# A change to a kernel

A Trainium2 kernel in raw Bass. Each change is traced through the code before it is run; then its result is given, and at the end why.

## The inputs

From the reference program:

~~~python
kernel_name = 'mk_macaron_d1_jaxref_r4_c71fda'
_drawn_inputs = setup_inputs
def setup_inputs(seed: int=0):
    np.random.seed(seed)
    _w = jnp.asarray
    def _L0_attn_setup():
        import jax, jax.numpy as jnp
        import numpy as np
        D_MODEL = 256
        key = jax.random.key(seed)
        kx, kq, kk, kv, ko = jax.random.split(key, 5)
        s = 1.0 / np.sqrt(D_MODEL)
        return {'x': jax.random.normal(kx, (4, 1024, D_MODEL), dtype=jnp.float32), 'W_q': jax.random.normal(kq, (D_MODEL, D_MODEL), dtype=jnp.float32) * s, 'W_k': jax.random.normal(kk, (D_MODEL, D_MODEL), dtype=jnp.float32) * s, 'W_v': jax.random.normal(kv, (D_MODEL, D_MODEL), dtype=jnp.float32) * s, 'W_o': jax.random.normal(ko, (D_MODEL, D_MODEL), dtype=jnp.float32) * s}
    _L0_attn_in = _L0_attn_setup()
    def _L0_ffn_setup():
        import jax, jax.numpy as jnp
        import numpy as np
        B, S, H, FF, E = (4, 1024, 256, 1024, 8)
        EPS = 1e-05
        key = jax.random.key(seed)
        ks = jax.random.split(key, 8)
        std = 0.02
        return {'x': jax.random.normal(ks[0], (B, S, H), jnp.float32), 'norm_weight': jnp.ones((H,), jnp.float32), 'router_w': jax.random.normal(ks[1], (E, H), jnp.float32) * std, 'router_b': jnp.zeros((E,), jnp.float32), 'fc1_w': jax.random.normal(ks[2], (E, FF, H), jnp.float32) * std, 'fc1_b': jnp.zeros((E, FF), jnp.float32), 'fc2_w': jax.random.normal(ks[3], (E, H, FF), jnp.float32) * std, 'fc2_b': jnp.zeros((E, H), jnp.float32)}
    _L0_ffn_in = _L0_ffn_setup()
    _d = {'L0_attn_x': _L0_attn_in['x'], 'L0_attn_W_q': _L0_attn_in['W_q'], 'L0_attn_W_k': _L0_attn_in['W_k'], 'L0_attn_W_v': _L0_attn_in['W_v'], 'L0_attn_W_o': _L0_attn_in['W_o'], 'L0_ffn_norm_weight': _L0_ffn_in['norm_weight'], 'L0_ffn_router_w': _L0_ffn_in['router_w'], 'L0_ffn_router_b': _L0_ffn_in['router_b'], 'L0_ffn_fc1_w': _L0_ffn_in['fc1_w'], 'L0_ffn_fc1_b': _L0_ffn_in['fc1_b'], 'L0_ffn_fc2_w': _L0_ffn_in['fc2_w'], 'L0_ffn_fc2_b': _L0_ffn_in['fc2_b']}
    _x0 = _d['L0_attn_x']
    _d['L0_attn_x'] = jax.random.normal(jax.random.fold_in(jax.random.key(seed), 1), (32, 512, 256), dtype=_x0.dtype)
    del _x0
    return _d
def setup_inputs(seed=0):
    import zlib
    import numpy as np
    out = dict(_drawn_inputs(seed))
    spreads = {'L0_ffn_norm_weight': (1.0, 0.2),
     'L0_ffn_router_b': (0.0, 0.525),
     'L0_ffn_fc1_b': (0.0, 0.276),
     'L0_ffn_fc2_b': (0.0, 0.1)}
    factors = {}
    for name, (base, spread) in spreads.items():
        noise = np.random.default_rng([zlib.crc32(name.encode()), seed]).standard_normal(out[name].shape)
        drawn = base * np.exp(spread * noise) if base else spread * noise
        out[name] = jnp.asarray(drawn.astype(out[name].dtype))
    for name, factor in factors.items():
        out[name] = (out[name] * factor).astype(out[name].dtype)
    return out
~~~

## The kernel

This version passes the check below. Parts that the changes do not touch are left out, as marked.

~~~python
from contextlib import ExitStack
import concourse.bass as bass
from concourse import mybir
from concourse.alu_op_type import AluOpType as ALU
F32 = mybir.dt.float32
F16 = mybir.dt.float16
BF16 = mybir.dt.bfloat16
I32 = mybir.dt.int32
U32 = mybir.dt.uint32
U8 = mybir.dt.uint8
ACT = mybir.ActivationFunctionType
AX = mybir.AxisListType
class Steps:
    def __init__(self, engine, sem):
        self.engine, self.sem, self.n = engine, sem, 0
    def done(self, instruction):
# ... lines 17 to 20 left out
    def link(self, instruction):
        self.done(instruction)
        self.sync()
def repeat(engine, steps, body, count, last=None, once=None):
# ... lines 25 to 37 left out
def wait(engine, sem, value):
    if not isinstance(value, int) or value > 0:
        engine.wait_ge(sem, value)
def macaron(nc, x, wq, wk, wv, wo_t, norm_w, router_t, router_b, fc1_t, fc1_b, fc2_t, fc2_b, out):
    P = 128
    B, S, D = x.shape
    T = B * S
# ... lines 45 to 47 left out
    KD = D // P
    KF = FF // P
    TG = S // P
    NG = T // S
    NC = CAP // S
# ... lines 53 to 58 left out
    SCORE = 1.0 / (D ** 0.5 * WS)
# ... lines 60 to 66 left out
    RING = 4
# ... lines 68 to 72 left out
    x1_d = nc.dram_tensor("x1_d", [T, D], F32).ap()
    z_d = nc.dram_tensor("z_d", [T, D], F32).ap()
    gate_d = nc.dram_tensor("gate_d", [NE * T, 1], F32).ap()
    def group(d, g):
        return d.rearrange("(g j p) d -> g p j d", p=P, j=TG)[g]
    ctx = ExitStack()
    with ctx:
        def sb(name, shape, dt, stack=ctx):
            return stack.enter_context(nc.sbuf_tensor(name, shape, dt))
        def sem(name):
            return ctx.enter_context(nc.semaphore(name))
# ... lines 84 to 87 left out
        ones_h = sb("ones_h", [P, P], F16)
        before = sb("before", [P, P], F32)
# ... lines 90 to 92 left out
        slot_row = sb("slot_row", [P, SLOTS * P], F16)
# ... lines 94 to 110 left out
        rw_h = sb("rw_h", [P, KD, NE], F16)
        rw_l = sb("rw_l", [P, KD, NE], F16)
        g_h = sb("g_h", [P, KD, D], F16)
        g_l = sb("g_l", [P, KD, D], F16)
        m_h = sb("m_h", [P, KD, D], F16)
        m_l = sb("m_l", [P, KD, D], F16)
        logits = sb("logits", [P, NT, NE], F32)
        mv = sb("mv", [P, RING, TG, 2], F32)
        bst = sb("bst", [P, RING, TG, 6], F32)
        nt = sb("nt", [P, 7, RING, TG], F32)
        zs = sb("zs", [P, RING, TG], F32)
        zb = sb("zb", [P, RING, TG], F32)
        ffn = ExitStack()
        w1_st = sb("w1_st", [P, KD, FF], F32, ffn)
        w2_st = sb("w2_st", [P, KF, D], F32, ffn)
        b2_st = sb("b2_st", [P, D], F32, ffn)
        w1_h = sb("w1_h", [P, 2, KD, FF], F16, ffn)
        w1_l = sb("w1_l", [P, 2, KD, FF], F16, ffn)
        w2_h = sb("w2_h", [P, 2, KF, D], F16, ffn)
        w2_l = sb("w2_l", [P, 2, KF, D], F16, ffn)
        b2_h = sb("b2_h", [P, D], F16, ffn)
        b2_l = sb("b2_l", [P, D], F16, ffn)
        b2_r = sb("b2_r", [P, 2, D], F16, ffn)
# ... lines 134 to 136 left out
        counts = sb("counts", [P, NE, P], F16, ffn)
        counts_now = sb("counts_now", [P, P], F16, ffn)
        first = sb("first", [P, NE, 1], F32, ffn)
        last_of = sb("last_of", [P, NE, 1], F32, ffn)
        tile_of = sb("tile_of", [P, SLOTS * P], F16, ffn)
        below = sb("below", [P, SLOTS * P], F16, ffn)
        seen = sb("seen", [P, NC, P], F16, ffn)
# ... lines 144 to 149 left out
        xe = sb("xe", [P, 2, TG, D], F32, shared)
        xt_h = sb("xt_h", [P, 2, KD, S], F16, shared)
        xt_l = sb("xt_l", [P, 2, KD, S], F16, shared)
        hf = sb("hf", [P, HF, S], F32, shared)
        hid_h = sb("hid_h", [P, 2, KF, S], F16, shared)
        hid_l = sb("hid_l", [P, 2, KF, S], F16, shared)
        ys = sb("ys", [P, 2, TG, D], F32, shared)
# ... lines 157 to 181 left out
        keys = [sb("key_1", [P, NE * P], F16, rout), sb("key_2", [P, NE * P], F16, rout)]
        byte = sb("byte", [P, 2, NE * P], F16, rout)
        thr_m = sb("thr_m", [P, P], F32, rout)
        rout.close()
        ffn.close()
        att = ExitStack()
        wst = sb("wst", [P, 4, KD, D], F32, att)
        xin = sb("xin", [P, WIDE, TG, D], F32, att)
        zz = sb("zz", [P, 2, TG, D], F32, att)
        zt_h = sb("zt_h", [P, 2, KD, S], F16, att)
        zt_l = sb("zt_l", [P, 2, KD, S], F16, att)
        u_h = sb("u_h", [P, KD, S], F16, att)
        u_l = sb("u_l", [P, KD, S], F16, att)
        v_h = sb("v_h", [P, TG, D], F16, att)
        v_l = sb("v_l", [P, TG, D], F16, att)
        pr = sb("pr", [P, TG, S], F32, att)
        pt_h = sb("pt_h", [P, 2, S], F16, att)
# ... lines 199 to 206 stand in the diff
        rinv = sb("rinv", [P, TG], F32, att)
        att.close()
        ps = [ctx.enter_context(nc.psum_tensor(f"ps{i}", [P, 2, 512], F32)) for i in range(4)]
        def bank(i):
            return ps[i // 2][:, i % 2, :]
        s_phase = sem("s_phase")
        s_pool, s_dve, s_act = sem("s_pool"), sem("s_dve"), sem("s_act")
        s_const, s_small, s_split = sem("s_const"), sem("s_small"), sem("s_split")
        s_wst = sem("s_wst")
        s_gm, s_gmh = sem("s_gm"), sem("s_gmh")
        s_in = [sem(f"s_in{i}") for i in range(WIDE)]
        s_mv, s_scale, s_z = sem("s_mv"), sem("s_scale"), sem("s_z")
        s_zst = [sem("s_zst0"), sem("s_zst1")]
        s_x2st = [sem("s_x2st0"), sem("s_x2st1")]
        s_tp, s_th, s_tl = sem("s_tp"), sem("s_th"), sem("s_tl")
        s_lg, s_lge = sem("s_lg"), sem("s_lge")
# ... lines 223 to 227 left out
        s_gate, s_gate_d = sem("s_gate"), sem("s_gate_d")
        s_weight = [sem(f"s_weight{c}") for c in range(NC)]
        s_bytes = sem("s_bytes")
        s_exp, s_pt, s_route, s_prr, s_cnt, s_tot = (sem(n) for n in ("s_exp", "s_pt", "s_route", "s_prr", "s_cnt", "s_tot"))
        s_w1d, s_w2d, s_b2d = sem("s_w1d"), sem("s_w2d"), sem("s_b2d")
        s_w1h, s_w1, s_w2h, s_w2 = sem("s_w1h"), sem("s_w1"), sem("s_w2h"), sem("s_w2")
        s_xe = [sem("s_xe0"), sem("s_xe1")]
        s_sc = [sem("s_sc0"), sem("s_sc1")]
        s_xt, s_xth, s_xtl = sem("s_xt"), sem("s_xth"), sem("s_xtl")
        s_h, s_gelu, s_hh, s_hl = sem("s_h"), sem("s_gelu"), sem("s_hh"), sem("s_hl")
        s_y, s_ys = sem("s_y"), sem("s_ys")
        s_tiles, s_pick, s_seen = sem("s_tiles"), sem("s_pick"), sem("s_seen")
        s_idx, s_b2 = sem("s_idx"), sem("s_b2")
        s_s, s_max, s_prob = sem("s_s"), sem("s_max"), sem("s_prob")
        s_ptp, s_pth, s_ptl = sem("s_ptp"), sem("s_pth"), sem("s_ptl")
# ... lines 243 to 249 stand in the diff
            return not isinstance(g, int) or 0 <= g < NG
        def turns(engine, turn, steps=None):
            for c in range(RING):
                n0 = steps.n if steps else 0
                turn(c, c)
            per = steps.n - n0 if steps else 0
            with engine.Fori(1, NG // RING) as i:
                for u in range(RING):
                    if steps:
                        steps.n = i * (RING * per) + (n0 + (u - RING + 1) * per)
                    turn(RING * i + u, u)
            if steps:
                steps.n = n0 + per * (NG - RING + 1)
            for c in range(NG, NG + RING):
                turn(c, c % RING)
        def flat(t):
            return t.rearrange("p a b -> p (a b)")
# ... lines 267 to 272 left out
        def _(sp):
            steps = Steps(sp, None)
            for dst, src in ((nw[:, :], norm_w), (rb[:, :], router_b.rearrange("(a e) -> a e", a=1).broadcast_to([P, NE])),
                             (b1[:, :, :], fc1_b),
                             (rw[:, :, :], router_t.rearrange("(k p) e -> p k e", p=P))):
                sp.dma_start(dst, src).then_inc(s_small, 16)
            def attention_weights():
                for dst, src in ((wst[:, 0], wq.rearrange("(k p) e -> p k e", p=P)),
# ... lines 281 to 283 left out
                    sp.dma_start(dst, src).then_inc(s_wst, 16)
            def scan_turns(i):
                for u in range(WIDE):
                    g = WIDE * i + u
                    wait(sp, s_z, g - WIDE + 1)
                    sp.dma_start(xin[:, u], group(xf, g)).then_inc(s_in[u], 16)
                    if on(g - LEAD):
                        z_out(g - LEAD, (u - LEAD) % 2)
            def z_out(g, v):
                sp.wait_ge(s_z, g + 1)
                sp.dma_start(group(z_d, g), zz[:, v]).then_inc(s_zst[v], 16)
            repeat(sp, steps, scan_turns, NG // WIDE, once=attention_weights)
            for g in range(NG - LEAD, NG):
                z_out(g, g % 2)
            sp.dma_start(x1_d.rearrange("(a b) d -> a (b d)", b=8), xf.rearrange("(a b) d -> a (b d)", b=8)).then_inc(s_copy, 16)
            for u in range(2):
                sp.wait_ge(s_zst[u], 16 * (NG // 2))
            stage_end(sp, 1)
            def ffn_loads(layer):
                for e in range(NE):
                    E = e + layer * NE
                    wait(sp, s_w1, KD * E)
                    sp.dma_start(w1_st[:, :, :], fc1_t[e].rearrange("(k p) f -> p k f", p=P)).then_inc(s_w1d, 16)
                    wait(sp, s_w2, 4 * E)
                    wait(sp, s_b2, E)
                    sp.dma_start(w2_st[:, :, :], fc2_t[e].rearrange("(k p) d -> p k d", p=P)).then_inc(s_w2d, 16)
                    sp.dma_start(b2_st[:, :], fc2_b[e].rearrange("(a d) -> a d", a=1).broadcast_to([P, D])).then_inc(s_b2d, 16)
                    if e == 0:
                        sp.wait_ge(s_gate, layer + 1)
# ... lines 313 to 329 stand in the diff
                sp.wait_ge(s_zst[u], 16 * NG)
            stage_end(sp, 3)
            ffn_loads(1)
            stage_end(sp, 4)
        @block.gpsimd
        def _(pool):
            steps = Steps(pool, s_pool)
            pool.memset(ident[:, :], 0.0)
            pool.memset(ident_b[:, :], 0.0)
            pool.memset(causal[:, :], 0.0)
            pool.memset(ones[:, :], 1.0)
            pool.memset(ones_h[:, :], 1.0)
            pool.memset(before[:, :], 1.0)
            pool.memset(minus_half[:, :, :], -0.5)
            pool.memset(minus_one[:, :, :], -1.0)
            pool.memset(eps[:, :, :], EPS)
# ... lines 346 to 366 left out
            def row_factors(at, n):
                m, v = mv[:, at:at + n, :, 0], mv[:, at:at + n, :, 1]
                a, r, q, q2, c, r2, minus_m = (nt[:, k, at:at + n, :] for k in range(7))
                steps.done(pool.tensor_tensor(minus_m, m, minus_one[:, 0:n, :], ALU.mult))
# ... lines 371 to 378 left out
            def scan_turns(i):
                for w in range(WIDE // 2):
                    pool.wait_ge(s_mv, (WIDE // 2) * i + (w + 1))
                    wait(pool, s_z, WIDE * i + 2 * (w - 1))
                    row_factors(2 * w % RING, 2).then_inc(s_scale, 1)
            repeat(pool, steps, scan_turns, NG // WIDE)
# ... lines 385 to 427 left out
                gather(N0 + 1)
                gates(layer)
                pool.wait_ge(s_gate_d, 16 * (layer + 1))
                weights(N0)
                weights(N0 + 1)
                pool.wait_ge(s_copy, 16)
                for m in range(LAST + 1):
                    if m + 2 < LAST:
                        gather(N0 + m + 2)
                        weights(N0 + m + 2)
                    if m >= 1:
                        scatter(N0 + m - 1)
                for u in range(2):
                    pool.wait_ge(s_sc[u], 16 * TG * (NC // 2) * NE * (layer + 1))
            gate_sums(0)
# ... lines 443 to 453 stand in the diff
                    row_factors(1, 1).then_inc(s_scale2, 1)
            turns(pool, att_turn, steps)
            stage_end(pool, 3)
            gate_sums(1)
            ffn_rows(1, z_d, outf)
            stage_end(pool, 4)
        @block.scalar
        def _(act):
            steps = Steps(act, s_act)
            def copy(dst, src, **kw):
                return act.activation(dst, src, ACT.Copy, **kw)
            act.wait_ge(s_small, 16 * 4)
            steps.link(copy(nws[:, :], nw[:, :], scale=WS))
            for k in range(KD):
                steps.link(copy(rws[:, k, :], rw[:, k, :], scale=nws[:, k:k + 1]))
                steps.link(copy(rw_h[:, k, :], rws[:, k, :]))
            copy(nbias[:, 0:1], nws[:, 0:1]).then_inc(s_split, 1)
            def attention_weights():
                act.wait_ge(s_gm, 1)
                for n, dst in enumerate((g_h, m_h)):
                    for k in range(KD):
                        last = copy(dst[:, k, :], bank(4 + n)[:, k * D:(k + 1) * D], scale=WS)
                last.then_inc(s_gmh, 1)
            def th(g, u):
                for k in range(KD):
                    act.wait_ge(s_tp, KD * g + (k + 1))
                    if k == 0:
                        wait(act, s_lg, g - 1)
                    copy(zt_h[:, u, k, :], ps[u][:, k, :]).then_inc(s_th, 1)
            def normalise(dst, src, at):
                for t in range(TG):
                    last = act.activation(dst[:, t, :], src[:, t, :], ACT.Identity, bias=zb[:, at, t:t + 1], scale=zs[:, at, t:t + 1])
                return last
            def scan_turns(i):
                for w in range(WIDE // 2):
                    act.wait_ge(s_scale, (WIDE // 2) * i + (w + 1))
                    for v in range(2):
                        g = WIDE * i + (2 * w + v)
                        wait(act, s_tp, KD * (g - 1))
                        wait(act, s_zst[v], 8 * WIDE * i + 16 * w)
                        normalise(zz[:, v], xin[:, 2 * w + v], (2 * w + v) % RING).then_inc(s_z, 1)
                        if on(g - 1):
                            th(g - 1, (v - 1) % 2)
            repeat(act, steps, scan_turns, NG // WIDE, once=attention_weights)
            th(NG - 1, (NG - 1) % 2)
            stage_end(act, 1)
            def route(layer):
# ... lines 501 to 503 left out
                octets = flat(ps[1][:, :, :]).bitcast(U8).rearrange("p (n four) -> p n four", four=4)
                for k in range(2):
                    last = copy(byte[:, k, :], octets[:, :, 1 - k])
                last.then_inc(s_bytes, 1)
                act.wait_ge(s_pt, 2 * layer + 2)
                copy(flat(p_r[:, :, :]), flat(ps[0][:, :, :])).then_inc(s_prr, 1)
                act.wait_ge(s_above, layer + 1)
                for e in range(NE):
                    last = copy(above_out[:, e, :], above[:, e, :], accum_out=per_expert[:, ABOVE, e:e + 1])
                last.then_inc(s_nabove, 1)
            def ffn(layer):
                N0, E0 = layer * NC * NE, layer * NE
                LAST = NC * NE
                def xt_hi(n):
                    wait(act, s_h, KF * (n - 1))
                    for k in range(KD):
                        act.wait_ge(s_xt, KD * n + (k + 1))
                        copy(xt_h[:, n % 2, k, :], ps[0][:, k, :]).then_inc(s_xth, 1)
                def gelu(n, f):
# ... lines 523 to 530 left out
                    copy(hid_h[:, n % 2, f, :], hf[:, f % HF, :], scale=HS).then_inc(s_hh, 1)
                def w1_hi(E, k):
# ... lines 533 to 535 left out
                    copy(w1_h[:, E % 2, k, :], w1_st[:, k, :], scale=nws[:, k:k + 1]).then_inc(s_w1h, 1)
                def w2_hi(E, h):
# ... lines 538 to 541 left out
                    copy(w2_h[:, E % 2, part, :], w2_st[:, part, :], scale=WS).then_inc(s_w2h, 1)
                def y_out(n, t):
# ... lines 544 to 549 left out
                    copy(ys[:, n % 2, t, :], bank(4 + t % 2)[:, 0:D], scale=weight[:, E % 2, k:k + 1]).then_inc(s_ys, 1)
# ... lines 551 to 575 left out
            def hi_halves(ready, n, dst, done, b=4):
                for k in range(KD):
                    act.wait_ge(ready, KD * n + (k + 1))
                    copy(dst[:, k * S:(k + 1) * S], bank(b + k)).then_inc(done, 1)
            def pth(a, q):
                act.wait_ge(s_ptp, TG * a + (q + 1))
                wait(act, s_o, TG * a + (q - 1))
                copy(pt_h[:, q % 2, 0:P * (q + 1)], bank(6 + q % 2)[:, 0:P * (q + 1)]).then_inc(s_pth, 1)
            def att_turn(c, u):
                f, a, r = c - 1, c - 2, c - 3
                if on(a):
                    for q in range(TG):
                        act.wait_ge(s_max, TG * a + (q + 1))
                        wait(act, s_ptp, TG * (a - 1) + (q + 1))
                        if q == 0:
                            wait(act, s_x2, TG * (a - 1))
                        act.activation(pr[:, q, 0:P * (q + 1)], bank(q)[:, 0:P * (q + 1)], ACT.Exp,
                                       bias=nbias[:, q:q + 1], scale=SCORE, accum_out=rsum[:, u % 2, q:q + 1]).then_inc(s_prob, 1)
# ... lines 594 to 621 stand in the diff
            ffn(1)
            stage_end(act, 4)
        @block.vector
        def _(dve):
            steps = Steps(dve, s_dve)
            link = steps.link
            def bc_j(ap):
                return ap.unsqueeze(2).broadcast_to([P, NE, P])
            dve.wait_ge(s_const, 1)
            dve.wait_ge(s_split, 1)
            link(dve.tensor_scalar(apart[:, :], apart[:, :], NE - 1, None, ALU.bitwise_and))
            link(dve.tensor_scalar(same_expert[:, :], apart[:, :], 0.0, None, ALU.is_equal))
            for k in range(KD):
                link(dve.tensor_tensor(rw_l[:, k, :], rws[:, k, :], rw_h[:, k, :], ALU.subtract))
            def attention_weights():
                dve.wait_ge(s_gmh, 1)
                for n, (lo, hi) in enumerate(((g_l, g_h), (m_l, m_h))):
                    for k in range(KD):
                        dve.scalar_tensor_tensor(lo[:, k, :], bank(4 + n)[:, k * D:(k + 1) * D], WS, hi[:, k, :], ALU.mult, ALU.subtract)
            def stats(src, turn):
                for t in range(TG):
                    steps.done(dve.bn_stats(bst[:, turn, t, :], src[:, t, :]))
# ... lines 644 to 648 left out
            def tl(g, u):
                for k in range(KD):
                    dve.wait_ge(s_th, KD * g + (k + 1))
                    dve.tensor_tensor(zt_l[:, u, k, :], ps[u][:, k, :], zt_h[:, u, k, :], ALU.subtract).then_inc(s_tl, 1)
            def group_logits(g, b, earlier=0):
                dve.wait_ge(s_lg, g + (earlier + 1))
                dve.scalar_tensor_tensor(logits[:, bass.ds(g * TG, TG), :], bank(b)[:, 0:TG * NE].rearrange("p (t e) -> p t e", t=TG), 1.0 / WS,
                                         rb[:, :].unsqueeze(1).broadcast_to([P, TG, NE]), ALU.mult, ALU.add).then_inc(s_lge, 1)
            def scan_turns(i):
                for w in range(WIDE // 2):
                    g = WIDE * i + 2 * w
                    wait(dve, s_scale, (WIDE // 2) * i + (w - 1))
                    for v in range(2):
                        dve.wait_ge(s_in[2 * w + v], 16 * i + 16)
                        last = stats(xin[:, 2 * w + v], (2 * w + v) % RING)
# ... lines 664 to 669 left out
            repeat(dve, steps, scan_turns, NG // WIDE)
            attention_weights()
            for g in range(NG, NG + 6):
                group_logits(g - 6, 6 + g % 2)
                if g < NG + 4:
                    tl(g - 4, g % 2)
            stage_end(dve, 1)
            def route(layer):
# ... lines 678 to 681 left out
                dve.wait_ge(s_lge, NG * (layer + 1))
                link(dve.tensor_reduce(mx, by_tile, AX.X, ALU.max))
                dve.tensor_tensor(by_tile, by_tile, over_e(mx), ALU.subtract).then_inc(s_route, 1)
# ... lines 685 to 689 left out
                p_top = flat(ps[1][:, :, :]).bitcast(BF16).rearrange("p (n two) -> p n two", two=2)[:, :, 1]
# ... lines 691 to 694 left out
                for part in range(3):
# ... lines 696 to 698 left out
                    steps.done(dve.tensor_scalar(steps3[:, :], one_two_three[:, :], step, None, ALU.mult))
# ... lines 700 to 703 left out
                    for i in range(ROUNDS[part]):
# ... lines 705 to 709 left out
                        if i > 0:
                            steps.sync()
                            steps.done(dve.tensor_scalar(unit[:, :], unit[:, :], 0.25, None, ALU.mult))
# ... lines 713 to 720 left out
                        steps.done(dve.scalar_tensor_tensor(found_f[:, :], unit[:, 0:1], passed[:, :], found_f[:, :], ALU.mult, ALU.add))
# ... lines 722 to 743 left out
                link(dve.tensor_tensor_scan(flat(scan[:, :, :]), flat(equal[:, :, :]), flat(equal[:, :, :]), 0.0, ALU.add, ALU.bypass))
                link(dve.memset(prev[:, 0:1], 0.0))
                link(dve.tensor_copy(prev[:, 1:NE], scan[:, 0:NE - 1, P - 1]))
                dve.tensor_tensor(n_equal, scan[:, :, P - 1], prev, ALU.subtract).then_inc(s_aux, 1)
                wait_tr(layer, 1)
                link(dve.tensor_scalar(need, bank(5)[:, P:P + NE], -1.0, float(CAP), ALU.mult, ALU.add))
                link(dve.tensor_tensor(lim, need, bank(5)[:, P + NE:P + 2 * NE], ALU.subtract))
# ... lines 751 to 755 left out
                link(dve.tensor_tensor_scan(flat(scan[:, :, :]), flat(mask[:, :, :]), flat(mask[:, :, :]), 0.0, ALU.add, ALU.bypass))
                link(dve.tensor_copy(prev[:, 1:NE], scan[:, 0:NE - 1, P - 1]))
                dve.tensor_tensor(n_mask, scan[:, :, P - 1], prev, ALU.subtract).then_inc(s_aux, 1)
                wait_tr(layer, 2)
                steps.done(dve.tensor_copy(first[:, :, 0], bank(5)[:, P + 2 * NE:P + 3 * NE]))
                steps.done(dve.tensor_tensor(last_of[:, :, 0], bank(5)[:, P + 2 * NE:P + 3 * NE], n_mask, ALU.add))
                link(dve.tensor_tensor(base, bank(5)[:, P + 2 * NE:P + 3 * NE], prev, ALU.subtract))
# ... lines 763 to 771 left out
            def tiles(e, E):
                wait(dve, s_pick, NC * E)
                steps.done(dve.tensor_copy(counts_now[:, :], counts[:, e, :]))
                steps.done(dve.tensor_scalar(tile_of[:, :], slot_row[:, :], first[:, e, :], None, ALU.is_ge))
                link(dve.tensor_scalar(below[:, :], slot_row[:, :], last_of[:, e, :], None, ALU.is_lt))
                dve.tensor_tensor(tile_of[:, :], tile_of[:, :], below[:, :], ALU.mult).then_inc(s_tiles, 1)
            def count_slots(E, q):
                dve.wait_ge(s_pick, NC * E + q + 1)
                for j in range(SLOTS // NC):
                    k = q * (SLOTS // NC) + j
                    steps.done(dve.tensor_scalar(seen[:, j, 0:P - 1], bank(6)[:, j * P:j * P + P - 1], slot_id[:, k:k + 1], 0.0,
# ... lines 783 to 795 left out
            def ffn(layer):
                N0, E0 = layer * NC * NE, layer * NE
                LAST = NC * NE
                def xt_lo(n):
                    for k in range(KD):
                        dve.wait_ge(s_xth, KD * n + (k + 1))
                        dve.tensor_tensor(xt_l[:, n % 2, k, :], ps[0][:, k, :], xt_h[:, n % 2, k, :], ALU.subtract).then_inc(s_xtl, 1)
                def hidden_lo(n, f):
                    dve.wait_ge(s_hh, KF * n + f + 1)
                    dve.scalar_tensor_tensor(hid_l[:, n % 2, f, :], hf[:, f % HF, :], HS, hid_h[:, n % 2, f, :],
                                             ALU.mult, ALU.subtract).then_inc(s_hl, 1)
                def w1_lo(E, k):
                    dve.wait_ge(s_w1h, KD * E + k + 1)
                    dve.scalar_tensor_tensor(w1_l[:, E % 2, k, :], w1_st[:, k, :], nws[:, k:k + 1], w1_h[:, E % 2, k, :],
                                             ALU.mult, ALU.subtract).then_inc(s_w1, 1)
                def b2_rows(E):
# ... lines 812 to 814 left out
                    link(dve.scalar_tensor_tensor(b2_l[:, :], b2_st[:, :], YS, b2_h[:, :], ALU.mult, ALU.subtract))
                    link(dve.tensor_scalar(b2_h[:, :], b2_h[:, :], pick0[:, :], None, ALU.mult))
                    dve.scalar_tensor_tensor(b2_r[:, E % 2], b2_l[:, :], pick1[:, :], b2_h[:, :], ALU.mult, ALU.add).then_inc(s_b2, 1)
                def w2_lo(E, h):
                    dve.wait_ge(s_w2h, 4 * E + h + 1)
                    part = slice(h * KF // 4, (h + 1) * KF // 4)
                    dve.scalar_tensor_tensor(flat(w2_l[:, E % 2, part, :]), flat(w2_st[:, part, :]), WS, flat(w2_h[:, E % 2, part, :]),
                                             ALU.mult, ALU.subtract).then_inc(s_w2, 1)
# ... lines 823 to 858 left out
            def lo_halves(ready, n, dst, hi, done, b=4):
                for k in range(KD):
                    dve.wait_ge(ready, KD * n + (k + 1))
                    cols = slice(k * S, (k + 1) * S)
                    dve.tensor_tensor(dst[:, cols], bank(b + k), hi[:, cols], ALU.subtract).then_inc(done, 1)
            def ptl(a, q):
                dve.wait_ge(s_pth, TG * a + (q + 1))
                dve.tensor_tensor(pt_l[:, q % 2, 0:P * (q + 1)], bank(6 + q % 2)[:, 0:P * (q + 1)],
                                  pt_h[:, q % 2, 0:P * (q + 1)], ALU.subtract).then_inc(s_ptl, 1)
            def residual(a, q, v, ring):
                if q == 0:
                    wait(dve, s_z2, a - 1)
# ... lines 871 to 875 left out
                dve.scalar_tensor_tensor(x2[:, v, q, :], bank(q)[:, 0:D], rinv[:, q:q + 1], xin[:, ring, q, :],
                                         ALU.mult, ALU.add).then_inc(s_x2, 1)
            def att_turn(c, u):
                f, a, r, v, ring = c - 1, c - 2, c - 3, u % 2, (u - 2) % RING
                def biases(q):
                    dve.wait_ge(s_s, TG * a + (q + 1))
                    if q == 0:
                        wait(dve, s_prob, TG * a)
                    link(dve.tensor_reduce(nmax[:, q:q + 1], bank(q)[:, 0:P * (q + 1)], AX.X, ALU.max, negate=True))
                    dve.tensor_scalar(nbias[:, q:q + 1], nmax[:, q:q + 1], SCORE, None, ALU.mult).then_inc(s_max, 1)
                if on(a):
                    for q in range(TG):
                        biases(q)
                if on(r - 1):
                    group_logits(r - 1, 7, NG)
# ... lines 891 to 898 stand in the diff
                    residual(a, 1, v, ring)
                    ptl(a, 3)
                if on(c):
                    dve.wait_ge(s_in[u], 16 * (NG // WIDE) + ((c - u) * (16 // RING) + 16))
                    dve.wait_ge(s_scale, c + NG // 2)
# ... lines 904 to 911 stand in the diff
                if on(a):
                    dve.wait_ge(s_x2, TG * (a + 1))
                    wait(dve, s_scale2, a)
                    stats(x2[:, v], 1).then_inc(s_mv2, 1)
                if on(f):
                    lo_halves(s_vh, f, flat(v_l[:, :, :]), flat(v_h[:, :, :]), s_vl)
            turns(dve, att_turn, steps)
            stage_end(dve, 3)
            route(1)
            ffn(1)
            stage_end(dve, 4)
        @block.tensor
        def _(pe):
            def split3(dst, lhs, rhs, first=True, last=True):
                (lh, ll), (rh, rl) = lhs, rhs
                pe.matmul(dst, lh, rh, start=first, stop=False)
                pe.matmul(dst, lh, rl, start=False, stop=False)
                return pe.matmul(dst, ll, rh, start=False, stop=last)
            pe.wait_ge(s_const, 1)
            def attention_weights():
                pe.wait_ge(s_wst, 16 * 4)
                for a, c, b in ((0, 1, 4), (2, 3, 5)):
                    for m in range(KD):
                        for k in range(KD):
                            last = pe.matmul(bank(b)[:, m * D:(m + 1) * D], wst[:, a, k, m * P:(m + 1) * P], wst[:, c, k, :],
                                             start=(k == 0), stop=(k == KD - 1))
                last.then_inc(s_gm, 1)
            def transposes(dst, src, done, free):
                for k in range(KD):
                    free(k)
                    for t in range(TG):
                        last = pe.transpose(dst[:, k, t * P:(t + 1) * P], src[:, t, k * P:(k + 1) * P], ident[:, :])
                    last.then_inc(done, 1)
            def logit_products(b, hi, lo):
                for t in range(TG):
                    for k in range(KD):
                        for n, (a, w) in enumerate(((hi, rw_h), (hi, rw_l), (lo, rw_h))):
                            last = pe.matmul(bank(b)[:, t * NE:(t + 1) * NE], a[:, k, t * P:(t + 1) * P], w[:, k, :],
                                             start=(k == 0 and n == 0), stop=(k == KD - 1 and n == 2))
                return last
            pe.wait_ge(s_split, 1)
            def tz(g, v):
                pe.wait_ge(s_z, g + 1)
                transposes(ps[v], zz[:, v], s_tp, lambda k: wait(pe, s_tl, KD * (g - 2) + (k + 1)))
            def lg(g, v):
                pe.wait_ge(s_tl, KD * (g + 1))
                wait(pe, s_lge, g - 1)
                logit_products(6 + v, zt_h[:, v], zt_l[:, v]).then_inc(s_lg, 1)
            def scan_turns(i):
                for u in range(RING):
                    g = RING * i + u
# ... lines 963 to 967 left out
            with pe.Fori(1, NG // RING) as i:
                scan_turns(i)
            lg(NG - 1, (NG - 1) % 2)
            stage_end(pe, 1)
            def route(layer):
                pe.wait_ge(s_route, 3 * layer + 2)
                for b in range(NT // PER):
                    last = pe.transpose(ps[1][:, b // 4, (b % 4) * P:(b % 4 + 1) * P], logits[:, b * PER:(b + 1) * PER, :].rearrange("p t e -> p (t e)"), ident[:, :])
                last.then_inc(s_pt, 1)
                for e in range(NE):
                    last = pe.transpose(ps[0][:, e // 4, (e % 4) * P:(e % 4 + 1) * P], logits[:, :, e], ident[:, :])
# ... lines 979 to 990 left out
            def ffn(layer):
                N0, E0 = layer * NC * NE, layer * NE
                LAST = NC * NE
                def xt(n):
                    pe.wait_ge(s_xe[n % 2], 16 * TG * (n // 2 + 1))
                    transposes(ps[0], xe[:, n % 2], s_xt, lambda k: wait(pe, s_xtl, KD * (n - 1) + (k + 1)))
                def fc1(n, f):
# ... lines 998 to 1003 left out
                    for k in range(KD):
                        last = split3(bank(FC1[f % 3]), (w1_h[:, E % 2, k, f * P:(f + 1) * P], w1_l[:, E % 2, k, f * P:(f + 1) * P]),
                                      (xt_h[:, n % 2, k, :], xt_l[:, n % 2, k, :]), k == 0, k == KD - 1)
                    last.then_inc(s_h, 1)
                def fc2(n, t):
# ... lines 1009 to 1015 left out
                    dst = bank(4 + t % 2)[:, 0:D]
                    pe.matmul(dst, ones_h[:, :], b2_r[:, E % 2, :], start=True, stop=False)
                    for f in range(KF):
                        cols = slice(t * P, (t + 1) * P)
                        last = split3(dst, (hid_h[:, n % 2, f, cols], hid_l[:, n % 2, f, cols]), (w2_h[:, E % 2, f, :], w2_l[:, E % 2, f, :]),
# ... lines 1021 to 1034 left out
                    n = N0 + m
                    ahead, c = n // NC + 1, n % NC
                    for t in range(TG):
                        if m < LAST:
                            fc1(n, 2 * t)
                            fc1(n, 2 * t + 1)
                        if m >= 1:
                            fc2(n - 1, t)
                        if t == 0 and m + 1 < LAST:
                            xt(n + 1)
                        if ahead < E0 + NE and c < 2 and t % 2 == 0:
                            pick(ahead, 2 * c + t // 2)
            route(0)
            ffn(0)
            stage_end(pe, 2)
            def scores(a, v, q):
# ... lines 1051 to 1063 stand in the diff
                wait(pe, s_ptl, TG * a + (q - 1))
                if q == 1:
                    wait(pe, s_lge, a + (NG - 1))
                for k in range(q + 1):
                    last = pe.transpose(bank(6 + q % 2)[:, k * P:(k + 1) * P], pr[:, q, k * P:(k + 1) * P], ident[:, :])
                last.then_inc(s_ptp, 1)
            def values(a, q):
                pe.wait_ge(s_ptl, TG * a + q + 1)
                if q == 0:
                    pe.wait_ge(s_vl, KD * (a + 1))
                for k in range(q + 1):
                    cols = slice(k * P, (k + 1) * P)
                    last = split3(bank(q)[:, 0:D], (pt_h[:, q % 2, cols], pt_l[:, q % 2, cols]), (v_h[:, k, :], v_l[:, k, :]),
                                  k == 0, k == q)
                last.then_inc(s_o, 1)
            def att_turn(c, u):
                f, a, r = c - 1, c - 2, c - 3
                zf = (u - 1) % 2
                if on(a):
                    for q in range(TG):
# ... lines 1084 to 1098 stand in the diff
                    pt(a, 2)
# ... lines 1100 to 1116 stand in the diff
                if on(f):
                    for h in range(2):
                        pe.wait_ge(s_ul, KD * f + (h + 1))
# ... lines 1120 to 1126 stand in the diff
            stage_end(pe, 3)
            route(1)
            ffn(1)
            stage_end(pe, 4)
def kernel(L0_attn_x, L0_attn_W_q, L0_attn_W_k, L0_attn_W_v, L0_attn_W_o, L0_ffn_norm_weight, L0_ffn_router_w,
           L0_ffn_router_b, L0_ffn_fc1_w, L0_ffn_fc1_b, L0_ffn_fc2_w, L0_ffn_fc2_b):
    import numpy as np
    import concourse.bacc as bacc
    from concourse.bass_utils import run_bass_kernel_spmd
    def lay(a):
        return np.ascontiguousarray(a)
    experts, ff, _ = L0_ffn_fc1_w.shape
    arrays = {
        "x": lay(L0_attn_x),
        "wq": lay(L0_attn_W_q),
# ... lines 1142 to 1158 left out
~~~

## The check

Each version is built for the chip and then run in the instruction-level simulator with its race detector on. The run must end, and the outputs must be finite and agree with the reference within bounds. A version can fail by a data race, a semaphore race, a deadlock, NaN or inf, wrong values, a read of memory that it has not written, or a refusal by the build. The simulator fills memory that was never written with NaN and refuses most reads of bytes that still belong to an earlier tile. The race detector takes semaphore waits and drains, with what follows from them, as order. Queue order serves between TensorE's matmuls and transposes, except in the row-tile case below; on another engine it does not order a compute instruction's write after an earlier compute instruction's read, whatever the distance. It also counts as data races, when nothing orders them, two engines on one PSUM bank and 32-partition quadrant, reads included; two matmuls from different row tiles of one tiling mode into one bank and quadrant; and two Pool instructions in which different Q7 cores both read or both write the same 16 partitions, the cores being counted from each operand's start partition. A wait on an engine's compute instruction covers its earlier compute instructions. Most reads of SBUF or PSUM bytes last written under another tensor's name are refused, padding included.

## Change 1, to the kernel above

~~~diff
--- before.py
+++ after.py
@@ -199,8 +199,10 @@
         pt_l = sb("pt_l", [P, 2, S], F16, att)
         x2 = sb("x2", [P, 2, TG, D], F32, att)
         z2 = sb("z2", [P, 2, TG, D], F32, att)
-        z2t_h = sb("z2t_h", [P, KD, S], F16, att)
-        z2t_l = sb("z2t_l", [P, KD, S], F16, att)
+        zr = sb("zr", [P, TG, 2, D], F16, att)
+        zc = sb("zc", [P, 2, 2, KD, S], F16, att)
+        z2r = sb("z2r", [P, TG, 2, D], F16, att)
+        z2c = sb("z2c", [P, 2, KD, S], F16, att)
         nmax = sb("nmax", [P, TG], F32, att)
         nbias = sb("nbias", [P, TG], F32, att)
         rsum = sb("rsum", [P, 2, TG], F32, att)
@@ -243,7 +245,8 @@
         s_o, s_x2 = sem("s_o"), sem("s_x2")
         s_u, s_uh, s_ul = sem("s_u"), sem("s_uh"), sem("s_ul")
         s_v, s_vh, s_vl = sem("s_v"), sem("s_vh"), sem("s_vl")
-        s_z2t, s_z2h, s_z2l = sem("s_z2t"), sem("s_z2h"), sem("s_z2l")
+        s_zrh, s_zrl, s_zc = sem("s_zrh"), sem("s_zrl"), sem("s_zc")
+        s_z2h, s_z2l, s_z2c = sem("s_z2h"), sem("s_z2l"), sem("s_z2c")
         s_aux, s_trp = sem("s_aux"), sem("s_trp")
         s_mv2, s_scale2, s_z2 = sem("s_mv2"), sem("s_scale2"), sem("s_z2")
         def on(g):
@@ -313,17 +316,28 @@
                         sp.dma_start(gate_d.rearrange("(e t p) a -> t e (p a)", e=NE, p=P), gate[:, :, :]).then_inc(s_gate_d, 16)
             ffn_loads(0)
             stage_end(sp, 2)
+            def columns(dst, src, done):
+                for t in range(TG):
+                    sp.dma_start_transpose(dst[:, :, :, t * P:(t + 1) * P].rearrange("p h k s -> p (h k) s"),
+                                           src[:, t].rearrange("p h d -> p (h d)")).then_inc(done, 16)
             def att_turn(c, u):
+                f, r = c - 1, c - 3
                 if on(c):
                     wait(sp, s_x2, TG * (c - RING + 1))
                     sp.dma_start(xin[:, u], group(x1_d, c)).then_inc(s_in[u], 16)
+                if on(f):
+                    sp.wait_ge(s_zrl, f + 1)
+                    wait(sp, s_s, TG * (f - 1))
+                    columns(zc[:, (u - 1) % 2], zr, s_zc)
                 if on(c - 3):
                     v = (u - 3) % 2
                     sp.wait_ge(s_x2, TG * (c - 2))
                     sp.dma_start(group(outf, c - 3), x2[:, v]).then_inc(s_x2st[v], 16)
-                if on(c - 4):
-                    sp.wait_ge(s_z2, c - 3)
-                    sp.dma_start(group(z_d, c - 4), z2[:, u % 2]).then_inc(s_zst[u % 2], 16)
+                if on(r):
+                    sp.wait_ge(s_z2l, r + 1)
+                    wait(sp, s_lg, r + NG)
+                    columns(z2c, z2r, s_z2c)
+                    sp.dma_start(group(z_d, r), z2[:, (u - 3) % 2]).then_inc(s_zst[(u - 3) % 2], 16)
             turns(sp, att_turn)
             for u in range(2):
                 sp.wait_ge(s_x2st[u], 16 * (NG // 2))
@@ -443,11 +457,17 @@
             ffn_rows(0, z_d, x1_d)
             stage_end(pool, 2)
             def att_turn(c, u):
+                a, f, r = c - 2, c - 1, c - 3
+                if on(f):
+                    pool.wait_ge(s_zrh, f + 1)
+                    pool.tensor_tensor(zr[:, :, 1, :], zz[:, (u - 1) % 2], zr[:, :, 0, :], ALU.subtract).then_inc(s_zrl, 1)
                 if on(c):
                     pool.wait_ge(s_mv, c + (NG // 2 + 1))
                     pool.wait_ge(s_z, c + NG)
                     row_factors(0, 1).then_inc(s_scale, 1)
-                a = c - 2
+                if on(r):
+                    pool.wait_ge(s_z2h, r + 1)
+                    pool.tensor_tensor(z2r[:, :, 1, :], z2[:, (u - 3) % 2], z2r[:, :, 0, :], ALU.subtract).then_inc(s_z2l, 1)
                 if on(a):
                     pool.wait_ge(s_mv2, a + 1)
                     wait(pool, s_z2, a)
@@ -594,28 +614,28 @@
                 if on(a):
                     pth(a, 0)
                     pth(a, 1)
-                if on(f):
-                    wait(act, s_s, TG * (f - 1))
-                    hi_halves(s_tp, f + NG, flat(zt_h[:, (u - 1) % 2]), s_th)
                 if on(a):
                     pth(a, 2)
                     pth(a, 3)
                 if on(r):
                     v = (u - 3) % 2
                     act.wait_ge(s_scale2, r + 1)
-                    act.wait_ge(s_lg, r + (NG - 1))
                     wait(act, s_zst[v], 16 * (NG // 2) + 8 * (r - v))
                     normalise(z2[:, v], x2[:, v], 1).then_inc(s_z2, 1)
+                    act.wait_ge(s_z2, r + 1)
+                    wait(act, s_z2c, 16 * TG * r)
+                    copy(z2r[:, :, 0, :], z2[:, v]).then_inc(s_z2h, 1)
                 if on(f):
                     hi_halves(s_u, f, flat(u_h[:, :, :]), s_uh)
-                if on(r):
-                    hi_halves(s_z2t, r, flat(z2t_h[:, :, :]), s_z2h, 0)
                 if on(f):
                     hi_halves(s_v, f, flat(v_h[:, :, :]), s_vh)
                 if on(c):
                     act.wait_ge(s_scale, c + (NG // 2 + 1))
-                    wait(act, s_tp, KD * (c + (NG - 1)))
+                    wait(act, s_zrl, c - 1)
                     normalise(zz[:, u % 2], xin[:, u], 0).then_inc(s_z, 1)
+                    act.wait_ge(s_z, c + (NG + 1))
+                    wait(act, s_zc, 16 * TG * c)
+                    copy(zr[:, :, 0, :], zz[:, u % 2]).then_inc(s_zrh, 1)
             turns(act, att_turn)
             stage_end(act, 3)
             route(1)
@@ -891,8 +911,6 @@
                 if on(a):
                     ptl(a, 0)
                     ptl(a, 1)
-                if on(f):
-                    lo_halves(s_th, f + NG, flat(zt_l[:, (u - 1) % 2]), flat(zt_h[:, (u - 1) % 2]), s_tl)
                 if on(a):
                     residual(a, 0, v, ring)
                     ptl(a, 2)
@@ -904,8 +922,6 @@
                     stats(xin[:, u], 0).then_inc(s_mv, 1)
                 if on(f):
                     lo_halves(s_uh, f, flat(u_l[:, :, :]), flat(u_h[:, :, :]), s_ul)
-                if on(r):
-                    lo_halves(s_z2h, r, flat(z2t_l[:, :, :]), flat(z2t_h[:, :, :]), s_z2l, 0)
                 if on(a):
                     residual(a, 2, v, ring)
                     residual(a, 3, v, ring)
@@ -1051,13 +1067,11 @@
                 if q == 0:
                     pe.wait_ge(s_ul, KD * (a + 1))
                 wait(pe, s_x2, TG * (a - 1) + q + 1)
-                if q < KD:
-                    wait(pe, s_z2l, KD * (a - 2) + (q + 1))
                 dst = bank(q)[:, 0:P * (q + 1)]
                 for k in range(KD):
                     cols = slice(q * P, (q + 1) * P)
                     split3(dst, (u_h[:, k, cols], u_l[:, k, cols]),
-                           (zt_h[:, v, k, 0:P * (q + 1)], zt_l[:, v, k, 0:P * (q + 1)]), k == 0, False)
+                           (zc[:, v, 0, k, 0:P * (q + 1)], zc[:, v, 1, k, 0:P * (q + 1)]), k == 0, False)
                 pe.matmul(bank(q)[:, P * q:P * (q + 1)], ident_b[:, :], causal[:, :], start=False, stop=True).then_inc(s_s, 1)
             def pt(a, q):
                 pe.wait_ge(s_prob, TG * a + (q + 1))
@@ -1084,15 +1098,10 @@
                         scores(a, u % 2, q)
                 if on(r - 1):
                     wait(pe, s_ptl, TG * (a - 1) + TG if on(a - 1) else TG * NG)
-                    pe.wait_ge(s_z2l, KD * r)
-                    logit_products(7, z2t_h[:, :, :], z2t_l[:, :, :]).then_inc(s_lg, 1)
+                    pe.wait_ge(s_z2c, 16 * TG * r)
+                    logit_products(7, z2c[:, 0], z2c[:, 1]).then_inc(s_lg, 1)
                 if on(a):
                     pt(a, 0)
-                if on(f):
-                    def rear_read(k):
-                        wait(pe, s_vl, KD * (f - 1) + (k + 1))
-                    pe.wait_ge(s_z, f + (NG + 1))
-                    transposes(ps[2], zz[:, zf], s_tp, rear_read)
                 if on(a):
                     pt(a, 1)
                     values(a, 0)
@@ -1100,17 +1109,13 @@
                     values(a, 1)
                     pt(a, 3)
                 if on(f):
-                    pe.wait_ge(s_tl, KD * (f + (NG + 1)))
+                    pe.wait_ge(s_zc, 16 * TG * (f + 1))
                     for m in range(KD):
+                        wait(pe, s_vl, KD * (f - 1) + (m + 1))
                         for k in range(KD):
                             last = split3(ps[2][:, m, :], (g_h[:, k, m * P:(m + 1) * P], g_l[:, k, m * P:(m + 1) * P]),
-                                          (zt_h[:, zf, k, :], zt_l[:, zf, k, :]), k == 0, k == KD - 1)
+                                          (zc[:, zf, 0, k, :], zc[:, zf, 1, k, :]), k == 0, k == KD - 1)
                         last.then_inc(s_u, 1)
-                if on(r):
-                    def front_read(k):
-                        pe.wait_ge(s_x2, TG * a + (k + 1) if on(a) else TG * NG)
-                    pe.wait_ge(s_z2, r + 1)
-                    transposes(ps[0], z2[:, (u - 3) % 2], s_z2t, front_read)
                 if on(a):
                     values(a, 2)
                     values(a, 3)
@@ -1120,7 +1125,7 @@
                         for t in (2 * h, 2 * h + 1):
                             for k in range(KD):
                                 cols = slice(t * P, (t + 1) * P)
-                                last = split3(ps[2][:, h, (t % 2) * D:(t % 2 + 1) * D], (zt_h[:, zf, k, cols], zt_l[:, zf, k, cols]),
+                                last = split3(ps[2][:, h, (t % 2) * D:(t % 2 + 1) * D], (zc[:, zf, 0, k, cols], zc[:, zf, 1, k, cols]),
                                               (m_h[:, k, :], m_l[:, k, :]), k == 0, k == KD - 1)
                         last.then_inc(s_v, 1)
             turns(pe, att_turn)
~~~

### Trace

1. The diff, hunk by hunk.
- Buffers: z2t_h and z2t_l go; zr, zc, z2r, z2c (F16) come.
- Semaphores: s_z2t goes; s_zrh, s_zrl, s_zc, s_z2c come; s_z2h and s_z2l get new meanings.
- SP: `columns` issues four DMA transposes per group, zr to zc and z2r to z2c; the z_d store moves from group c-4 to r = c-3.
- Pool: two subtractions, writing zr[:, :, 1, :] and z2r[:, :, 1, :].
- Act: PSUM hi copies go; SBUF hi copies of zz and z2 come; the waits on s_tp and s_lg go.
- DVE: two lo_halves go.
- PE: both transposes (ps[2], ps[0]) and their waits go; scores, logits, u and v read zc or z2c.

2. Shapes. B=32, S=512, D=256, so NG=32, TG=4, KD=2. Source `src[:, t]` is [128, 2, 256], flattened to [128, 512]. Element h*256+k*128+p of row s must land at partition p, block 2h+k, column s. The destination `"p h k s -> p (h k) s"` has h stride 1024 and k stride 512, so it merges into [128, 4, 128]. zc[:, slot, 0, k] is therefore the hi half of feature block k, as zt_h[:, slot, k] was. The logits get z2c[:, 0] of shape [P, KD, S], which fits `a[:, k, t*P:(t+1)*P]`.

3. Legality. The Trainium skill's DMA page wants an HWDGE issuer, an SBUF destination, 2-byte data, partitions in multiples of 16 and 32-byte alignment. SP issues, the data is F16, 128 partitions, and t steps by 256 bytes. The exact builder signature is not printed. Two transposing streams would corrupt each other, but both uses sit on SP, one stream. Pool reads only SBUF (zz, zr, z2, z2r), with every operand starting at partition 0, so its cores keep to their own partitions.

4. Space. Added: zr 4096, zc 8192, z2r 4096, z2c 4096 bytes per partition; removed 4096; net 16384. att reuses the closed ffn region. ffn weights come to about 51 KiB, and shared without hf to 56 KiB, with more unseen; att with WIDE=8 comes to about 112 KiB after growth. The total cannot be formed, but the growth largely sits beneath the other overlay.

5. Does zr get overwritten too early? Act, group c: `wait(act, s_zc, 16 * TG * c)` means groups 0..c-1 are all transposed. c=0 skips; c=1 needs 64; c=31 needs 1984. Pool's lo write for f waits `s_zrh, f + 1`, which follows that wait. SP waits `s_zrl, f + 1` before reading. Hi and lo fill all of zr before each read.

6. Can s_zc be met by the wrong increments? Four DMAs per group share it, and a partial count says nothing. PE waits 64*(f+1). Group f+1's DMAs need s_zrl f+2, hence s_zrh f+2, hence Act past s_zc = 64*(f+1). No later transpose is in flight before the full count. For s_z2c the same gate is `wait(act, s_z2c, 16 * TG * r)`.

7. zz reuse. Act writes slot c%2 after `wait(act, s_zrl, c - 1)`: group c-2 has been subtracted. That Pool step waited for s_zrh, so Act's own copy read is covered too. The copy reads after `act.wait_ge(s_z, c + (NG + 1))`, which orders Act against its own write.

8. z2 reuse. Slot v for r waits s_zst at 256+8*(r-v). r=0 gives 256, the scan's stores; r=2 gives 272, the store of group 0; r=31 gives 496, which is fifteen attention stores in slot 1. That store is issued only after `sp.wait_ge(s_z2l, r + 1)`, so Pool's and Act's reads precede it. SP's slot (u-3)%2 equals r%2.

9. zc reuse. Slot f%2 held f-2, read by u and v in turn f-1 and by scores(f-2) in turn f. SP waits `TG * (f - 1)`, exactly the scores through f-2; PE completes in order, so u and v are covered. scores takes v=u%2, which is a%2 as a=c-2. z2c: SP waits s_lg NG+r, meaning logits through r-1; r=0 needs only the scan's 32.

10. PSUM bank 4+m. The removed transposes carried the s_vl wait; does u still have it? `wait(pe, s_vl, KD * (f - 1) + (m + 1))` gives -1 and 0 for f=0 (skipped), 1 and 2 for f=1. DVE's s_vl follows s_vh, so Act's read of the bank is covered as well. v still waits on s_ul before overwriting u.

11. PSUM banks 0 and 1. The s_z2l wait in scores guarded the z2 transposes, which are gone. The remaining reader of bank q from the previous group is residual, and `wait(pe, s_x2, TG * (a - 1) + q + 1)` guards it. Act's exp read is before pt, through s_prob, hence before values. Bank 7 keeps the s_ptl and s_lge waits.

12. Other consequences of removed waits. The s_lg wait on Act guarded z2t_h, now absent. SP reloads xin[c%4] after s_x2 of group c-4; Act's normalise read of that slot came before s_zrl of c-4, already waited for by SP. u_h and v_h rewrites still follow s_u and s_v, which PE emits after the scores or values that read the older contents.

13. Deadlock, a middle turn c=10: f=9, a=8, r=7.
SP: loads xin 10 on s_x2 28 (groups to 6, DVE turn 8), transposes 9 on s_zrl 10 and s_s 32 (PE turn 9), then r=7 on s_z2l 8 and s_lg 39.
s_lg 39 is group 6's logits, early in PE turn 10, needing s_z2c 448, which SP turn 9 supplied.
s_zrl 10 needs Act's copy at the end of turn 9, then Pool's first action of turn 10.
PE's u waits s_zc 640 from SP's earlier step in turn 10. Act's s_u wait lies after z2h 7, so Pool and SP can go on.
Act's closing copy of 10 waits s_zc 640, also issued. Pool emits s_scale for c before waiting on z2h. Every edge points back or earlier in the turn.

14. Ends. c=0: Act writes zz 0 and zr; no f. c=3: r=0 first runs, s_z2c wait skipped. c=34: r=31, s_lg 63 is produced by PE in that turn. c=35: PE waits s_z2c 2048 and does logits 31. All transposes are thus consumed before stage 3 ends; the z_d stores are awaited at 16*NG.

15. Values. hi is F16 of the normalised value and lo the exact difference rounded to F16; transposing afterwards rather than before leaves the same pair. Pool's `steps` counter is untouched, since the new subtractions go outside it.

16. Weighing. No fault was found in ordering, counts, layout or slots. The riskiest access is the transposes' overwrite of zc[:, f%2], closed by `wait(sp, s_s, TG * (f - 1))`. What remains uncertain is the builder's acceptance of the three-dimensional DMA transpose and the unseen space total. The forecast is a pass.

Verdict before the run: it passes the check (chance of passing: 76 in 100).

### Result

The version failed with a data race.

~~~text
PsumBankConflict: PSUM bank conflict (core 0): PE WRITE(ps3) and the earlier DVE READ(ps3) both use PSUM bank 7, partitions 0-31, and nothing orders them: the earlier instruction is DVE instruction #2391 and engine PE is only synchronized with DVE instructions through #2390.
Prior Instruction I-11392 : DVE TensorScalarPtr wait:S[s_lg]>=63 out=[dt.float32@logits_set+960:[[1024, 128], [1, 32]]] in=[dt.float32@ps3_set+512:[[1024, 128], [1, 32]], 0.015625, dt.float32@rb_set:[[8, 128], [0, 4], [1, 8]]] op0=AluOpType.mult reverse0=False op1=AluOpType.add reverse1=False apply_transpose=False is_tensor_scalar_addr=False is_scalar_tensor_tensor=True is_tensor_tensor_scan=False negate_second_output=False  update:S[s_lge]++1
Current Instruction I-20316 :  PE Matmult wait:S[s_z2c]>=2048 out=[dt.float32@ps3_set+512:[[1024, 128], [1, 8]]] in=[dt.float16@rw_h_set:[[16, 128], [1, 8]], dt.float16@z2c_set:[[2048, 128], [1, 128]]] start_tensor_calc=True stop_tensor_calc=False tile_size=(128, 128) tile_position=(0, 0) 
~~~

## Trying a fix

PE writes logits of group 31 into bank 7 (its s_z2c>=2048 is 16*TG*32, turn c=35) while DVE's read of group 30 (s_lg>=63, turn 34) is unordered. PE's only attention wait on s_lge is in `pt(a, 1)`: `wait(pe, s_lge, a + (NG - 1))`. Its last run is a=31 in turn 33, value 62, covering group 29; turn 34 has no a. The other ordering came from `pe.wait_ge(s_z2l, KD * r)`: DVE made those increments in turn c-1 after `group_logits`, and the change replaced it by `s_z2c`, counted by DMAs. A repair that keeps both in bank 7 must make the logits of group r-1 wait for the read of group r-2, s_lge count NG+r-1. Placed at the logits it serves every turn; in other turns pt already supplies it.

~~~diff
--- before.py
+++ after.py
@@ -1099,4 +1099,5 @@
                 if on(r - 1):
                     wait(pe, s_ptl, TG * (a - 1) + TG if on(a - 1) else TG * NG)
+                    pe.wait_ge(s_lge, r + (NG - 1))
                     pe.wait_ge(s_z2c, 16 * TG * r)
                     logit_products(7, z2c[:, 0], z2c[:, 1]).then_inc(s_lg, 1)
~~~

At r=32 the wait asks 63, which DVE gives in turn 34 from logits PE has already issued, so no cycle arises. At r=1 it asks 32, the scan's count. The next s_lge increment needs an s_lg that PE raises after the wait, so counts stay clean. The report falls in the last turn, so earlier turns most likely hold. The remaining risk is a hidden fault in what follows, the stage end and the second feed-forward pass. Chance of passing: 90 in 100.

The patched version passed the check.

The run bears out the missing order between DVE's read and PE's next logits, and shows no second fault behind it; it was not made on a chip. The patch cures the fault. It gives up no part of the change, and outside turn 35 adds no order that `pt` had not already supplied. SP could supply the order instead (not run), by waiting on `s_lge` in place of `s_lg` in `wait(sp, s_lg, r + NG)`.

## Why change 1 failed

The rule comes from the check: PE may not write a bank and quadrant that DVE reads unless a wait orders them. Before the change, the wait on `s_z2l` before the logits gave that order in every turn, the last included.

On a chip (not run) the transposes give DVE time, but nothing guarantees it. The Trainium skill's PSUM page makes a TensorE write overlapping a VectorE read in one bank and quadrant a hardware error with wrong data.

The trace in hindsight. Step 11 went wrong: "Bank 7 keeps the s_ptl and s_lge waits." Neither was evaluated at the last turn. It followed the `s_z2l` wait removed from `scores`, but not the one removed from the logits.

Step 14 reached the exact instruction, "c=35: PE waits s_z2c 2048 and does logits 31", yet listed only who produces its input, not who last read its output bank. The printed `TG * (a - 1) + TG if on(a - 1) else TG * NG` gives 128 at both c=34 and c=35, while DVE's `if on(r - 1):` still runs `group_logits` at c=34. That settles it before any run.

Step 12 is also false where it says that "The s_lg wait on Act guarded z2t_h". Its count, `r + (NG - 1)`, covers the logits only through group r-2. It ordered `normalise(z2[:, v], ...)` after PE's transposes of z2 for group r-2, while z2t_h was guarded by the wait on `s_z2t`, whose transposes PE issued after the logits of group r-1. Those z2 transposes are gone, so this error did not cause the failure.

Step 4's WIDE=8 is not printed; its sums otherwise recount, and the point is not decisive.

To carry over. When a wait on an engine's semaphore is removed, or replaced by one on a DMA or another engine, list every earlier read or write by the old engine that it also ordered, and evaluate the remaining waits in the drain turns where conditional blocks drop out.
